# Final feed-forward activation transposes moved from TensorE to DMA, with weight turns issued directly after quantisation and the last loop re-staged

A Trainium2 kernel in Tile, reviewed for correctness before it was run.

## The reference

~~~python
import numpy as np
import jax
import jax.numpy as jnp
def _softmax(x, axis=-1):
    return jax.nn.softmax(x, axis=axis)
def _gelu(x):
    return jax.nn.gelu(x, approximate=True)
def _silu(x):
    return jax.nn.silu(x)
def _sigmoid(x):
    return jax.nn.sigmoid(x)
def _layernorm(x, axis=-1, eps=1e-05):
    m = jnp.mean(x, axis=axis, keepdims=True)
    v = jnp.var(x, axis=axis, keepdims=True)
    return (x - m) / jnp.sqrt(v + eps)
def _scatter_add(tgt, idx, src, axis=0):
    return tgt.at[idx].add(src)
def _segment_sum(src, seg, n):
    return jax.ops.segment_sum(src, seg, n)
kernel_name = 'mk_xattn_ffn_d2_seqx_r4_85f874'
def setup_inputs(seed: int=0):
    np.random.seed(seed)
    _w = jnp.asarray
    def _rec_inputs():
        import jax
        import jax.numpy as jnp
        _rk = jax.random.key(seed)
        x = 7.22e-05 + 1 * jax.random.normal(jax.random.fold_in(_rk, 1), (8, 100, 512), jnp.float32)
        _lenS = 100 - jax.random.randint(jax.random.fold_in(_rk, 7), (8,), 0, max(1, 100 // 4) + 1, jnp.int32)
        _lenS2 = 361 - jax.random.randint(jax.random.fold_in(_rk, 8), (8,), 0, max(1, 361 // 4) + 1, jnp.int32)
        _ctx_512P = jax.random.normal(jax.random.fold_in(_rk, 11), (8, 16, 128), jnp.float32)
        _ctx_512c = jax.random.dirichlet(jax.random.fold_in(_rk, 511), 0.3 * jnp.ones((16,), jnp.float32), (8, 361))
        _ctx_512t = jnp.einsum('bsk,bkd->bsd', _ctx_512c, _ctx_512P)
        _ctx_512t = _ctx_512t * jax.lax.rsqrt(jnp.mean(jnp.square(_ctx_512t)) + 1e-12) * 0.953939
        ctx_512 = -0.000514642 + 1.00011 * (_ctx_512t + 0.3 * jax.random.normal(jax.random.fold_in(_rk, 611), (8, 361, 128), jnp.float32))
        return (x, ctx_512)
    x, ctx_512 = _rec_inputs()
    def _L0_xattn_setup():
        import jax, jax.numpy as jnp
        import numpy as np
        B, S, H, NH, L = (2, 512, 512, 16, 128)
        HD = H // NH
        key = jax.random.key(seed)
        k1, k2, k3, k4, k5 = jax.random.split(key, 5)
        scale = 0.02
        return {'q': jax.random.normal(k1, (B, S, H), dtype=jnp.float32), 'latent_kv': jax.random.normal(k2, (B, S, L), dtype=jnp.float32), 'Wq': jax.random.normal(k3, (H, H), dtype=jnp.float32) * scale, 'Wkv_expand': jax.random.normal(k4, (2 * H, L), dtype=jnp.float32) * scale, 'Wout': jax.random.normal(k5, (H, H), dtype=jnp.float32) * scale}
    _L0_xattn_all = _L0_xattn_setup()
    _L0_xattn_in = {k: v for k, v in _L0_xattn_all.items() if k in ('Wq', 'Wkv_expand', 'Wout')}
    del _L0_xattn_all
    def _L0_ffn_setup():
        import jax, jax.numpy as jnp
        import numpy as np
        TOP_K = 2
        key = jax.random.key(seed)
        ks = jax.random.split(key, 5)
        B, T, D, E, H = (4, 512, 512, 8, 352)
        s = 1.0 / np.sqrt(D)
        sh = 1.0 / np.sqrt(H)
        return {'x': jax.random.normal(ks[0], (B, T, D), dtype=jnp.float32), 'Wg': jax.random.normal(ks[1], (E, D), dtype=jnp.float32) * s, 'W1': jax.random.normal(ks[2], (E, H, D), dtype=jnp.float32) * s, 'W2': jax.random.normal(ks[3], (E, H, D), dtype=jnp.float32) * s, 'W3': jax.random.normal(ks[4], (E, D, H), dtype=jnp.float32) * sh}
    _L0_ffn_all = _L0_ffn_setup()
    _L0_ffn_in = {k: v for k, v in _L0_ffn_all.items() if k in ('Wg', 'W1', 'W2', 'W3')}
    del _L0_ffn_all
    def _L1_xattn_setup():
        import jax, jax.numpy as jnp
        import numpy as np
        B, S, L = (2, 256, 256)
        DIM_Q, H, K, D_C, D_CQ, R = (512, 16, 128, 128, 384, 64)
        def _rope_tables(seq_len, dim, dtype):
            inv_freq = 1.0 / 10000.0 ** (jnp.arange(0, dim, 2, dtype=dtype) / dim)
            t = jnp.arange(seq_len, dtype=dtype)
            freqs = t[:, None] * inv_freq[None, :]
            sin = jnp.repeat(jnp.sin(freqs), 2, axis=-1)
            cos = jnp.repeat(jnp.cos(freqs), 2, axis=-1)
            return (sin, cos)
        def _rotate_half(x):
            h = x.shape[-1] // 2
            return jnp.concatenate([-x[..., h:], x[..., :h]], axis=-1)
        key = jax.random.key(seed)
        ks = jax.random.split(key, 8)
        s_in = 1.0 / np.sqrt(DIM_Q)
        s_k = 1.0 / np.sqrt(K)
        s_cq = 1.0 / np.sqrt(D_CQ)
        s_c = 1.0 / np.sqrt(D_C)
        return {'hidden_q': jax.random.normal(ks[0], (B, S, DIM_Q), jnp.float32), 'kv_c': jax.random.normal(ks[1], (B, L, D_C), jnp.float32), 'Wq': jax.random.normal(ks[2], (H * K, DIM_Q), jnp.float32) * s_in, 'w_kc_q': jax.random.normal(ks[3], (H, K, D_CQ), jnp.float32) * s_k, 'w_kc_kv': jax.random.normal(ks[4], (H, K, D_C), jnp.float32) * s_k, 'W_qr': jax.random.normal(ks[5], (H, D_CQ, R), jnp.float32) * s_cq / np.sqrt(R), 'W_kr': jax.random.normal(ks[6], (H, D_C, R), jnp.float32) * s_c, 'Wo': jax.random.normal(ks[7], (DIM_Q, H * K), jnp.float32) * s_k}
    _L1_xattn_all = _L1_xattn_setup()
    _L1_xattn_in = {k: v for k, v in _L1_xattn_all.items() if k in ('Wq', 'w_kc_q', 'w_kc_kv', 'W_qr', 'W_kr', 'Wo')}
    del _L1_xattn_all
    def _L1_ffn_setup():
        import jax, jax.numpy as jnp
        import numpy as np
        QMAX = 127.0
        EPS = 1e-08
        def _quant_dequant(v, axis):
            scale = jnp.max(jnp.abs(v), axis=axis, keepdims=True) / QMAX
            scale = jnp.maximum(scale, EPS)
            q = jnp.clip(jnp.round(v / scale), -QMAX, QMAX)
            return q * scale
        def _ste(v, axis):
            return v + jax.lax.stop_gradient(_quant_dequant(v, axis) - v)
        key = jax.random.key(seed)
        k1, k2, k3 = jax.random.split(key, 3)
        H, I = (512, 1408)
        x = jax.random.normal(k1, (4, 512, H), dtype=jnp.float32)
        w_gate_up = jax.random.normal(k2, (2 * I, H), dtype=jnp.float32) * H ** (-0.5)
        w_down = jax.random.normal(k3, (H, I), dtype=jnp.float32) * I ** (-0.5)
        return {'x': x, 'w_gate_up': w_gate_up, 'w_down': w_down}
    _L1_ffn_all = _L1_ffn_setup()
    _L1_ffn_in = {k: v for k, v in _L1_ffn_all.items() if k in ('w_gate_up', 'w_down')}
    del _L1_ffn_all
    return {'x': x, 'ctx_512': ctx_512, 'L0_xattn_Wq': _L0_xattn_in['Wq'], 'L0_xattn_Wkv_expand': _L0_xattn_in['Wkv_expand'], 'L0_xattn_Wout': _L0_xattn_in['Wout'], 'L0_ffn_Wg': _L0_ffn_in['Wg'], 'L0_ffn_W1': _L0_ffn_in['W1'], 'L0_ffn_W2': _L0_ffn_in['W2'], 'L0_ffn_W3': _L0_ffn_in['W3'], 'L1_xattn_Wq': _L1_xattn_in['Wq'], 'L1_xattn_w_kc_q': _L1_xattn_in['w_kc_q'], 'L1_xattn_w_kc_kv': _L1_xattn_in['w_kc_kv'], 'L1_xattn_W_qr': _L1_xattn_in['W_qr'], 'L1_xattn_W_kr': _L1_xattn_in['W_kr'], 'L1_xattn_Wo': _L1_xattn_in['Wo'], 'L1_ffn_w_gate_up': _L1_ffn_in['w_gate_up'], 'L1_ffn_w_down': _L1_ffn_in['w_down']}
def reference(x, ctx_512, L0_xattn_Wq, L0_xattn_Wkv_expand, L0_xattn_Wout, L0_ffn_Wg, L0_ffn_W1, L0_ffn_W2, L0_ffn_W3, L1_xattn_Wq, L1_xattn_w_kc_q, L1_xattn_w_kc_kv, L1_xattn_W_qr, L1_xattn_W_kr, L1_xattn_Wo, L1_ffn_w_gate_up, L1_ffn_w_down):
    import jax
    import jax.numpy as jnp
    def _L0_xattn_ref(q, latent_kv, Wq, Wkv_expand, Wout):
        import jax, jax.numpy as jnp
        import numpy as np
        B, S, H, NH, L = (2, 512, 512, 16, 128)
        HD = H // NH
        b, sq, _ = q.shape
        sk = latent_kv.shape[1]
        qp = q @ Wq.T
        kv = latent_kv @ Wkv_expand.T
        k, v = jnp.split(kv, 2, axis=-1)
        qh = qp.reshape(b, sq, NH, HD).transpose(0, 2, 1, 3)
        kh = k.reshape(b, sk, NH, HD).transpose(0, 2, 1, 3)
        vh = v.reshape(b, sk, NH, HD).transpose(0, 2, 1, 3)
        inv_sqrt_d = 1.0 / jnp.sqrt(jnp.float32(HD))
        scores = jnp.einsum('bhqd,bhkd->bhqk', qh, kh) * inv_sqrt_d
        causal = jnp.tril(jnp.ones((sq, sk), dtype=bool))
        scores = jnp.where(causal, scores, jnp.finfo(scores.dtype).min)
        attn = jax.nn.softmax(scores, axis=-1)
        out = jnp.einsum('bhqk,bhkd->bhqd', attn, vh)
        out = out.transpose(0, 2, 1, 3).reshape(b, sq, H)
        return out @ Wout.T
    def _L0_ffn_ref(x, Wg, W1, W2, W3):
        import jax, jax.numpy as jnp
        import numpy as np
        TOP_K = 2
        E = Wg.shape[0]
        scores = jnp.einsum('btd,ed->bte', x, Wg)
        topk_s, topk_i = jax.lax.top_k(scores, TOP_K)
        probs = jax.nn.softmax(topk_s, axis=-1)
        onehot = (topk_i[..., None] == jnp.arange(E)).astype(x.dtype)
        w = jnp.einsum('btk,btke->bte', probs, onehot)
        y = jnp.zeros_like(x)
        for e in range(E):
            h = jax.nn.silu(jnp.einsum('btd,hd->bth', x, W1[e])) * jnp.einsum('btd,hd->bth', x, W2[e])
            y = y + w[..., e:e + 1] * jnp.einsum('bth,dh->btd', h, W3[e])
        return y
    def _L1_xattn_ref(hidden_q, kv_c, Wq, w_kc_q, w_kc_kv, W_qr, W_kr, Wo):
        import jax, jax.numpy as jnp
        import numpy as np
        B, S, L = (2, 256, 256)
        DIM_Q, H, K, D_C, D_CQ, R = (512, 16, 128, 128, 384, 64)
        def _rope_tables(seq_len, dim, dtype):
            inv_freq = 1.0 / 10000.0 ** (jnp.arange(0, dim, 2, dtype=dtype) / dim)
            t = jnp.arange(seq_len, dtype=dtype)
            freqs = t[:, None] * inv_freq[None, :]
            sin = jnp.repeat(jnp.sin(freqs), 2, axis=-1)
            cos = jnp.repeat(jnp.cos(freqs), 2, axis=-1)
            return (sin, cos)
        def _rotate_half(x):
            h = x.shape[-1] // 2
            return jnp.concatenate([-x[..., h:], x[..., :h]], axis=-1)
        b, s, _ = hidden_q.shape
        l = kv_c.shape[1]
        q_hk = (hidden_q @ Wq.T).reshape(b, s, H, K)
        q_big = jnp.einsum('bshk,hkq->bshq', q_hk, w_kc_q)
        sin, cos = _rope_tables(l, D_C, kv_c.dtype)
        kv_rope = kv_c * cos[None] + _rotate_half(kv_c) * sin[None]
        q_r = jnp.einsum('bshq,hqr->bhsr', q_big, W_qr)
        k_r = jnp.einsum('bld,hdr->bhlr', kv_rope, W_kr)
        scores = jnp.einsum('bhsr,bhlr->bhsl', q_r, k_r)
        attn = jax.nn.softmax(scores, axis=-1)
        ctx_c = jnp.einsum('bhsl,bld->bhsd', attn, kv_rope)
        ctx_lat = jnp.einsum('bhsd,hkd->bshk', ctx_c, w_kc_kv)
        out = ctx_lat.reshape(b, s, H * K) @ Wo.T
        return out
    def _L1_ffn_ref(x, w_gate_up, w_down):
        import jax, jax.numpy as jnp
        import numpy as np
        QMAX = 127.0
        EPS = 1e-08
        def _quant_dequant(v, axis):
            scale = jnp.max(jnp.abs(v), axis=axis, keepdims=True) / QMAX
            scale = jnp.maximum(scale, EPS)
            q = jnp.clip(jnp.round(v / scale), -QMAX, QMAX)
            return q * scale
        def _ste(v, axis):
            return v + jax.lax.stop_gradient(_quant_dequant(v, axis) - v)
        I = w_down.shape[1]
        xq = _ste(x, axis=-1)
        w1q = _ste(w_gate_up, axis=-1)
        gate_up = jnp.einsum('bsh,oh->bso', xq, w1q)
        gate, up = (gate_up[..., :I], gate_up[..., I:])
        h = jax.nn.silu(gate) * up
        hq = _ste(h, axis=-1)
        w2q = _ste(w_down, axis=-1)
        return jnp.einsum('bsi,oi->bso', hq, w2q)
    x = x + _L0_xattn_ref(_layernorm(x, axis=-1), ctx_512, L0_xattn_Wq, L0_xattn_Wkv_expand, L0_xattn_Wout)
    x = x + _L0_ffn_ref(_layernorm(x, axis=-1), L0_ffn_Wg, L0_ffn_W1, L0_ffn_W2, L0_ffn_W3)
    x = x + _L1_xattn_ref(_layernorm(x, axis=-1), ctx_512, L1_xattn_Wq, L1_xattn_w_kc_q, L1_xattn_w_kc_kv, L1_xattn_W_qr, L1_xattn_W_kr, L1_xattn_Wo)
    x = x + _L1_ffn_ref(_layernorm(x, axis=-1), L1_ffn_w_gate_up, L1_ffn_w_down)
    return x
_drawn_inputs = setup_inputs
def setup_inputs(seed=0):
    import zlib
    import numpy as np
    out = dict(_drawn_inputs(seed))
    spreads = {}
    factors = {'L0_xattn_Wq': 4.658}
    for name, (base, spread) in spreads.items():
        noise = np.random.default_rng([zlib.crc32(name.encode()), seed]).standard_normal(out[name].shape)
        drawn = base * np.exp(spread * noise) if base else spread * noise
        out[name] = jnp.asarray(drawn.astype(out[name].dtype))
    for name, factor in factors.items():
        out[name] = (out[name] * factor).astype(out[name].dtype)
    return out
~~~

## The kernel before

This version passed the check below.

Parts that the change does not touch are left out, as marked.

~~~python
import math
from contextlib import ExitStack
import numpy as np
import concourse.bass as bass
import concourse.tile as tile
from concourse import mybir
from concourse.bass import ds, ts
from concourse.masks import make_identity
from concourse._compat import with_exitstack
F32 = mybir.dt.float32
BF16 = mybir.dt.bfloat16
I32 = mybir.dt.int32
AF = mybir.ActivationFunctionType
ALU = mybir.AluOpType
AX = mybir.AxisListType
P = 128
B, S, D = 8, 100, 512
N = B * S
L, DC = 361, 128
KC = D // P
NT = (N + P - 1) // P
ROWS = [min(P, N - t * P) for t in range(NT)]
HALF = N // 2
NH0, HD0 = 16, 32
NE, HE = 8, 352
CAP = 256
W = D + 4
NR = NT * P
HCH = [(0, 128), (128, 128), (256, 96)]
NH1, R1, CQ = 16, 64, 384
LC, LP = 3, 121
NI = 1408
OT, IT = 2 * NI // P, NI // P
LN_EPS = 1e-5
QMAX, QEPS = 127.0, 1e-8
RND = 1.5 * 2.0**23
NEG = -1e30
# ... lines 38 to 45 left out
):
    nc = tc.nc
    def open_pool(name, bufs=1, side="left"):
        guard = tc.tile_pool(name=name, bufs=bufs, side=side)
        pool = guard.__enter__()
        return pool, lambda: guard.__exit__(None, None, None)
    psum = ctx.enter_context(tc.tile_pool(name="psum", bufs=8, space=bass.MemoryType.PSUM))
    keep = ctx.enter_context(tc.tile_pool(name="keep", bufs=1))
    small = ctx.enter_context(tc.tile_pool(name="small", bufs=4))
    rows = ctx.enter_context(tc.tile_pool(name="rows", bufs=2))
    def bank(dtype=F32):
        cols = 512 if dtype == F32 else 1024
        return psum.tile([P, cols], dtype, tag="bank", name="bank")
    turn = [0]
    def evacuate(dst, src):
        turn[0] += 1
        if turn[0] % 2:
            nc.vector.tensor_copy(dst, src)
        else:
            nc.scalar.copy(dst, src)
    ident = keep.tile([P, P], F32, tag="ident", name="ident")
    make_identity(nc, ident)
    ident_bf = keep.tile([P, P], BF16, tag="ident_bf", name="ident_bf")
    nc.vector.tensor_copy(ident_bf, ident)
    ln_eps = keep.tile([P, 1], F32, tag="ln_eps", name="ln_eps")
    nc.vector.memset(ln_eps, LN_EPS)
    SB = NE * CAP // P
# ... lines 73 to 75 left out
    xs = [keep.tile([P, D], F32, tag=f"x{t}", name=f"x{t}") for t in range(NT)]
    def layernorm(t, xn=None):
        r = ROWS[t]
        stats = small.tile([P, 6], F32, tag="stats", name="stats")
        nc.vector.bn_stats(stats[:r], xs[t][:r])
        mv = small.tile([P, 2], F32, tag="mv", name="mv")
        nc.vector.bn_aggr(mv[:r], stats[:r])
        sd = small.tile([P, 1], F32, tag="sd", name="sd")
        nc.scalar.activation(sd[:r], mv[:r, 1:2], AF.Sqrt, bias=ln_eps[:r])
        rstd = small.tile([P, 1], F32, tag="rstd", name="rstd")
        nc.vector.reciprocal(rstd[:r], sd[:r])
        if xn is None:
            xn = rows.tile([P, D], F32, tag="xn", name="xn")
# ... lines 89 to 93 left out
        for t, r in enumerate(ROWS):
            xn = layernorm(t)
            pt = bank().rearrange("p (c q) -> p c q", c=KC)
            for c in range(KC):
                nc.tensor.transpose(pt[:, c, :r], xn[:r, ts(c, P)], ident[:r, :r])
            evacuate(xnT[:, :, ds(t * P, r)], pt[:, :, :r])
    def quantise(v, q, scale, tmp, r, n):
        amax = small.tile([P, 1], F32, tag="amax", name="amax")
        nc.vector.tensor_reduce(amax[:r], v, AX.X, ALU.max, apply_absolute_value=True)
        nc.vector.tensor_scalar(scale, amax[:r], 1.0 / QMAX, QEPS, ALU.mult, ALU.max)
        inv = small.tile([P, 1], F32, tag="inv", name="inv")
        nc.vector.reciprocal(inv[:r], scale)
        nc.vector.tensor_scalar(tmp, v, inv[:r], RND, ALU.mult, ALU.add)
        nc.vector.tensor_scalar(q, tmp, RND, None, ALU.subtract)
    fold, close_fold = open_pool("fold", side="right")
    ate, close_ate = open_pool("attn0_early", side="right")
    at, close_at = open_pool("attn0")
    atw, close_atw = open_pool("attn0w", bufs=2)
    zeros = at.tile([P, D], F32, tag="zeros", name="zeros")
    nc.gpsimd.memset(zeros, 0.0)
    nobody = at.tile([P, SB, W - D], F32, tag="nobody", name="nobody")
    nc.gpsimd.memset(nobody, 0.0)
    nc.gpsimd.iota(
        nobody[:, :, 3].rearrange("p (e i) -> p e i", e=NE), pattern=[[0, NE], [P, CAP // P]],
        base=NR, channel_multiplier=1, allow_small_or_imprecise_dtypes=True,
    )
    ctx0 = ate.tile([P, B, S], F32, tag="ctx0", name="ctx0")
    wkv_sb = ate.tile([P, 2 * D], F32, tag="wkv", name="wkv_sb")
    wq_sb = ate.tile([P, KC, D], F32, tag="wq", name="wq_sb")
    xnT = ate.tile([P, KC, N], F32, tag="xnT", name="xnT0")
    wout_sb = at.tile([P, KC, D], F32, tag="wout", name="wout_sb")
# ... lines 125 to 145 left out
    mask = at.tile([S, 4, S], BF16, tag="mask", name="mask")
# ... lines 147 to 151 left out
    kT = at.tile([P, KC, N], F32, tag="kT", name="kT")
    oT = at.tile([P, KC, N], F32, tag="oT", name="oT")
    mv0 = at.tile([P, NT, 2], F32, tag="mv0", name="mv0")
    nc.gpsimd.memset(mv0, 1.0)
    sd0 = at.tile([P, NT], F32, tag="sd0", name="sd0")
    rstd0 = at.tile([P, NT], F32, tag="rstd0", name="rstd0")
    mvs = keep.tile([P, NT, 2], F32, tag="mvs", name="mvs")
# ... lines 159 to 171 left out
    def token_stats(mvs, t0, t1):
        for t in range(t0, t1):
            r = ROWS[t]
            stats = small.tile([P, 6], F32, tag="stats", name="stats")
# ... lines 176 to 180 left out
    def token_norm(t):
        r = ROWS[t]
        xn = ate.tile([P, D], F32, tag="xn0", name=f"xn0_{t}", bufs=NT)
# ... lines 184 to 193 left out
    def queries0(b, n, parts=(0, 1)):
        per = 4 // n
        if parts[0] == 0:
            qT = atw.tile([P, KC, n * S], F32, tag=f"qT{n}", name=f"qT{b}")
# ... lines 198 to 213 left out
    def context_values(b):
        pv = bank()
        nc.tensor.matmul(pv[:S], ctx0[:, b, :], wkv_sb[:, D:], start=True, stop=True)
        v = atw.tile([S, D], F32, tag="v", name=f"v{b}", bufs=4)
        nc.scalar.copy(v, pv[:S])
        return v
    def attn0_scores(b, qT):
# ... lines 221 to 233 left out
        s = atw.tile([S, NH0, S], F32, tag="s", name=f"s{b}")
        mx = atw.tile([S, NH0], F32, tag="mx", name="mx")
        sm = atw.tile([S, NH0], F32, tag="sm", name="sm")
        return sc, s, mx, sm
    def less_max(sc, s, mx, j):
        rows4 = sc[j][:S, : 4 * S].rearrange("p (g k) -> p g k", g=4)
        nc.vector.tensor_reduce(mx[:, ts(j, 4)], rows4, AX.X, ALU.max)
        nc.vector.tensor_tensor(
            s[:, ts(j, 4), :], rows4,
# ... lines 243 to 246 left out
    def shares(s, sm, half):
        part = s[:, ts(half, 8), :]
        nc.vector.tensor_reduce(sm[:, ts(half, 8)], part, AX.X, ALU.add)
        rs = atw.tile([S, 8], F32, tag="rs", name="rs")
        nc.vector.reciprocal(rs, sm[:, ts(half, 8)])
        nc.gpsimd.tensor_tensor(part, part, rs.unsqueeze(2).to_broadcast([S, 8, S]), ALU.mult)
    def weights_columns(s):
        pT = atw.tile([S, NH0, S], F32, tag="pT", name="pT")
# ... lines 255 to 262 left out
    def attn0_values(b, v, pT):
        po = bank()
        for g in range(4):
            for j in range(4):
                nc.tensor.matmul(
                    po[ds(HD0 * j, HD0), ts(g, S)], v[:, ts(4 * g + j, HD0)],
                    pT[:, 4 * j + g, :], start=True, stop=True,
                )
        nc.scalar.copy(
            oT[:, :, ts(b, S)], po[:, : KC * S].rearrange("p (c q) -> p c q", c=KC)
        )
    QD = D // 4
    def project_part(t, po, lhs, rhs, chunks, c0, c1):
        r = ROWS[t]
        for c in range(c0, c1):
            if r == P:
                nc.tensor.matmul(
                    po[:, :D], lhs[:, c, ds(t * P, r)], rhs[:, c, :],
                    start=(c == 0), stop=(c == chunks - 1),
                )
                continue
            for j in range(4):
                nc.tensor.matmul(
                    po[ds(r * j, r), :QD], lhs[:, c, ds(t * P, r)], rhs[:, c, ts(j, QD)],
                    start=(c == 0), stop=(c == chunks - 1),
                )
    def project_add(t, po):
        r = ROWS[t]
        if r == P:
            nc.vector.tensor_tensor(xs[t], po[:, :D], xs[t], ALU.add)
            return
        for j in range(4):
            cols = xs[t][:r, ts(j, QD)]
            nc.vector.tensor_tensor(cols, po[ds(r * j, r), :QD], cols, ALU.add)
    def project_tile(t, lhs, rhs, chunks):
        po = bank()
        project_part(t, po, lhs, rhs, chunks, 0, chunks)
        project_add(t, po)
    queries_of, halves_of, soft, vals, xn0 = {}, {}, {}, {}, {}
    def first_norm(t0, t1):
# ... lines 303 to 309 left out
    def take_columns(*tiles):
        for t in tiles:
            token_columns(t, xn0.pop(t))
    def begin(b):
        soft[b] = attn0_scores(b, queries_of.pop(b))
        for j in range(2):
            less_max(*soft[b][:3], j)
    def first_half(b, between=lambda: None):
        _, s, mx, sm = soft[b]
        exponentials(s, 0)
# ... lines 320 to 322 left out
        less_max(*soft[b][:3], 3)
    def second_half(b, between=lambda: None):
        _, s, _, sm = soft[b]
        exponentials(s, 1)
        between()
        shares(s, sm, 1)
    def columns_of_weights(b):
        return weights_columns(soft.pop(b)[1])
    def finish_batch(b, pT):
        attn0_values(b, vals.pop(b), pT)
    for _ in range(2):
        nc.tensor.matmul(bank()[:, :384], zeros[:, :P], zeros[:, :384], start=True, stop=True)
# ... lines 335 to 355 left out
    for b in range(2, 6):
# ... lines 357 to 367 left out
        elif b == 5:
            queries0(6, 2, (1,))
            take_values(6, 7)
        else:
            take_columns(*{2: (4,), 4: (5, 6)}[b])
        if b < 4:
            project_tile(b - 2, oT, wout_sb, KC)
    close_ate()
    ew, close_ew = open_pool("ew", bufs=2, side="right")
    def load_expert(e):
        a = ew.tile([P, KC, HE], F32, tag="w1", name=f"w1_{e}")
        nc.sync.dma_start(a, w1[e].rearrange("(c p) h -> p c h", p=P))
        b = ew.tile([P, KC, HE], F32, tag="w2", name=f"w2_{e}")
        nc.sync.dma_start(b, w2[e].rearrange("(c p) h -> p c h", p=P))
        c = ew.tile([P, 3, D], F32, tag="w3", name=f"w3_{e}")
        for m, (m0, mr) in enumerate(HCH):
            nc.sync.dma_start(c[:mr, m, :], w3[e, ds(m0, mr), :])
        return a, b, c
    fw, close_fw = open_pool("fold_in", bufs=2, side="right")
    wqf = fold.tile([P, KC, NH1 * R1], F32, tag="wqf", name="wqf")
    gp, close_gp = open_pool("gate", side="right")
    GC = P // KC
    wg_sb = gp.tile([P, KC, GC], F32, tag="wg", name="wg_sb")
    nc.gpsimd.memset(wg_sb, 0.0)
    nc.sync.dma_start(wg_sb[:, :, :NE], wg.rearrange("(c p) e -> p c e", p=P))
    add_up = gp.tile([P, NE], F32, tag="add_up", name="add_up")
# ... lines 394 to 397 left out
    def gate_tile(tag, dtype=F32):
        return gp.tile([P, NT, NE], dtype, tag=tag, name=tag)
    def gate_col(tag, dtype=F32):
        return gp.tile([P, NT], dtype, tag=tag, name=tag)
# ... lines 402 to 406 left out
    before = gp.tile([P, P], BF16, tag="before", name="before")
# ... lines 408 to 412 left out
    ones_bf = gp.tile([P, P], BF16, tag="ones_bf", name="ones_bf")
    nc.gpsimd.memset(ones_bf, 1.0)
    spill = gp.tile([P, 2, NT], F32, tag="spill", name="spill")
# ... lines 416 to 419 left out
    x_all = gp.tile([P, NT, W], F32, tag="x_all", name="x_all")
# ... lines 421 to 447 left out
    def gate_columns(t0, t1):
        xT = at.tile([P, KC, (t1 - t0) * P], F32, tag=f"gT{t0}", name=f"gT{t0}")
        for t in range(t0, t1):
            r = ROWS[t]
            pt = bank().rearrange("p (c q) -> p c q", c=KC)
            for c in range(KC):
                nc.tensor.transpose(pt[:, c, :r], x_all[:r, t, ts(c, P)], ident[:r, :r])
            dst = xT[:, :, ds((t - t0) * P, r)]
            if (t - t0) % 2:
                nc.vector.tensor_copy(dst, pt[:, :, :r])
            else:
                nc.scalar.copy(dst, pt[:, :, :r])
        return xT
    def gate_scores(t0, t1, xT):
        n = sum(ROWS[t0:t1])
        parts = at.tile([P, n], F32, tag=f"parts{t0}", name=f"parts{t0}")
# ... lines 464 to 484 left out
    def rank_choices(t0, t1):
# ... lines 486 to 492 left out
        for k in range(2):
            m, top, hot = ms[k], tops[k], hots[k]
            nc.vector.tensor_reduce(m[:, g], s[:, g, :], AX.X, ALU.max)
            nc.vector.tensor_tensor(cand[:, g, :], s[:, g, :], over_experts(m), ALU.is_equal)
            nc.vector.tensor_tensor(cand[:, g, :], cand[:, g, :], rank[:, g, :], ALU.mult)
            nc.vector.tensor_reduce(top[:, g], cand[:, g, :], AX.X, ALU.max)
            nc.vector.tensor_tensor(hot[:, g, :], rank[:, g, :], over_experts(top), ALU.is_equal)
            if k == 1:
# ... lines 501 to 507 left out
        for r, c0, c1 in ((P, t0, full), (ROWS[-1], full, t1)):
            if c0 < c1:
                nc.vector.tensor_tensor(
                    both[:r, c0:c1, :], hots[0][:r, c0:c1, :], hots[1][:r, c0:c1, :], ALU.add
                )
        for t in range(max(t0, 1), t1):
            nc.vector.tensor_tensor(
                earlier[:, t, :], earlier[:, t - 1, :], both[:, t - 1, :], ALU.add
            )
        nc.vector.tensor_scalar(p1[:, g], p2[:, g], 1.0, None, ALU.add)
        nc.vector.reciprocal(p1[:, g], p1[:, g])
        nc.vector.tensor_tensor(p2[:, g], p2[:, g], p1[:, g], ALU.mult)
        nc.vector.tensor_tensor(x_all[:, g, D], p1[:, g], p2[:, g], ALU.subtract)
    def give_slots(t0, t1):
# ... lines 522 to 543 left out
        for t in range(t0, t1):
            r = ROWS[t]
            for k in range(2):
                d = nc.gpsimd.indirect_dma_start(
                    out=x_slot,
                    out_offset=bass.IndirectOffsetOnAxis(ap=to_i[k][:r, t : t + 1], axis=0),
                    in_=x_all[:r, t, :], in_offset=None,
                )
                tc.declare_no_dep(
# ... lines 553 to 555 left out
    def fold_load(i):
        wq_p = fw.tile([P, 2, D], F32, tag="wq_p", name=f"wq_p{i}")
        nc.sync.dma_start(wq_p, wq1[ds(2 * i * P, 2 * P), :].rearrange("(j p) d -> p j d", p=P))
        kq_p = fw.tile([P, 2, CQ // P, P], F32, tag="kq_p", name=f"kq_p{i}")
        qr_p = fw.tile([P, 2, CQ // P, R1], F32, tag="qr_p", name=f"qr_p{i}")
# ... lines 561 to 564 left out
    def fold_first(i, wq_p, kq_p, qr_p):
# ... lines 566 to 572 left out
        a_p = fw.tile([P, 2 * R1], F32, tag="a_p", name=f"a_p{i}")
        nc.scalar.copy(a_p, pa[:, : 2 * R1])
        return i, wq_p, a_p
    def fold_second(i, wq_p, a_p):
# ... lines 577 to 581 left out
        f_p = fw.tile([P, D], F32, tag="f_p", name=f"f_p{i}")
# ... lines 583 to 589 left out
    def fold_pair(i):
        fold_third(*fold_second(*fold_first(*fold_load(i))))
    pairs_left = list(range(2, NH1 // 2))
    loaded = [fold_load(0), fold_load(1)]
    begin(6)
    po = bank()
    project_part(2, po, oT, wout_sb, KC, 0, 2)
    pT = columns_of_weights(5)
    first_half(6)
    finish_batch(5, pT)
    second_half(6, lambda: token_stats(mvs, 0, 1))
    project_part(2, po, oT, wout_sb, KC, 2, KC)
    project_add(2, po)
    begin(7)
    po = bank()
    project_part(3, po, oT, wout_sb, KC, 0, 2)
    pT = columns_of_weights(6)
    first_half(7)
    finish_batch(6, pT)
    second_half(7, lambda: token_stats(mvs, 1, 2))
    nc.scalar.activation(sd0[:, 0:1], ln_eps, AF.Sqrt)
    project_part(3, po, oT, wout_sb, KC, 2, KC)
    project_add(3, po)
    token_stats(mvs, 2, 4)
    token_scales(mvs, sd_all, rstd_all, 0, 4)
# ... lines 615 to 626 left out
    gate_scores(0, 5, xT)
    po = bank()
    project_part(5, po, oT, wout_sb, KC, 0, KC)
    rank_choices(0, 5)
    give_slots(0, 5)
    part = fold_first(*loaded.pop(0))
    project_add(5, po)
    token_stats(mvs, 5, 6)
    token_scales(mvs, sd_all, rstd_all, 5, 7)
    nc.scalar.activation(sd0[:, 0:1], ln_eps, AF.Exp)
    for t in range(5, 7):
        gate_norm(t)
    part = fold_second(*part)
    xT = gate_columns(5, 7)
    fold_third(*part)
    gate_scores(5, 7, xT)
    part = fold_first(*loaded.pop(0))
    rank_choices(5, 7)
    give_slots(5, 7)
    part = fold_second(*part)
    pn = bank()
    for t in range(NT):
# ... lines 649 to 651 left out
    most = small.tile([P, 1], F32, tag="most", name="most")
    nc.vector.tensor_reduce(most, pn[:, :NE], AX.X, ALU.max)
    spilt = gp.tile([P, 1], I32, tag="spilt", name="spilt")
    nc.vector.tensor_scalar(spilt, most, float(CAP), None, ALU.is_gt)
    for n in range(2):
        loaded.append(fold_load(pairs_left.pop(0)))
    following = fold_first(*loaded.pop(0))
    fold_third(*part)
    fold_third(*fold_second(*following))
    close_atw()
    close_at()
    qw, close_qw = open_pool("qw")
    w1q = qw.tile([P, KC, 2 * NI], BF16, tag="w1q", name="w1q")
    w2q = qw.tile([P, IT, D], BF16, tag="w2q", name="w2q")
    sw = qw.tile([P, OT + KC], F32, tag="sw", name="sw")
    wkr_sb = qw.tile([P, NH1 // 2, DC], F32, tag="wkr", name="wkr_sb")
    cos_sb = qw.tile([LP, LC, DC], F32, tag="cos", name="cos_sb")
    sin_sb = qw.tile([LP, LC, DC], F32, tag="sin", name="sin_sb")
    nc.sync.dma_start(wkr_sb, wkr)
    nc.sync.dma_start(cos_sb, rope_cos)
    nc.sync.dma_start(sin_sb, rope_sin)
    def load_gate_up(n):
        w = qin.tile([P, D], F32, tag="gu", name=f"gu{n}", bufs=GB)
        nc.sync.dma_start(w, wgu[ts(n, P), :])
        return n, w
    def load_down(n):
        w = qin.tile([P, NI], F32, tag="dn", name=f"dn{n}", bufs=1)
        nc.sync.dma_start(w, wdn[ts(n, P), :])
        return n, w
    def quantise_gate_up(n, w):
        q = qin.tile([P, D], BF16, tag="gu_q", name=f"gu_q{n}", bufs=GB)
        quantise(w, q, sw[:, n : n + 1], w, P, D)
        return n, q
    def turn_gate_up(n, q):
        nc.sync.dma_start_transpose(w1q[:, :, ts(n, P)], q)
    def transpose_hidden(q, r, dst):
        for i0, cnt in ((0, 8), (8, IT - 8)):
            pt = bank(BF16).rearrange("p (c q) -> p c q", c=8)
            for i in range(cnt):
                nc.tensor.transpose(pt[:, i, :r], q[:r, ts(i0 + i, P)], ident_bf[:r, :r])
            evacuate(dst[:, ds(i0, cnt), :], pt[:, :cnt, :r])
    def quantise_down(n, w):
        q = qin.tile([P, NI], BF16, tag="dn_q", name=f"dn_q{n}", bufs=1)
        quantise(w, q, sw[:, OT + n : OT + n + 1], w, P, NI)
        return n, q
    def turn_down(n, q):
        nc.sync.dma_start_transpose(w2q[:, :, ts(n, P)], q)
    qin, close_qin = open_pool("weights_in")
    slot_rows, close_slot_rows = open_pool("slot_rows", bufs=2)
    gate_up_left = list(range(OT))
    HC = CAP // P
    GB = 3
    gate_up_in = [load_gate_up(gate_up_left.pop(0)) for _ in range(GB)]
    down_in = load_down(0)
    def quantise_next(turns):
        if gate_up_in:
            turns.append(quantise_gate_up(*gate_up_in.pop(0)))
            if gate_up_left:
                gate_up_in.append(load_gate_up(gate_up_left.pop(0)))
    turns = []
    for _ in range(GB):
        quantise_next(turns)
    in_order.__exit__(None, None, None)
    spills = nc.values_load(spilt[0:1, 0:1], min_val=0, max_val=1)
    with tc.If(spills > 0, preferred_fallthrough_block=False):
        sp, close_sp = open_pool("spill", side="right")
        wts = sp.tile([P, NT, NE], F32, tag="wts", name="wts")
        for k in range(2):
            nc.vector.scalar_tensor_tensor(
                probs[k], slot1[k], 0.0, probs[k], ALU.is_equal, ALU.mult
            )
            nc.vector.tensor_tensor(
                hots[k], hots[k], probs[k].unsqueeze(2).to_broadcast([P, NT, NE]), ALU.mult
            )
        nc.vector.tensor_tensor(wts, hots[0], hots[1], ALU.add)
        for t in range(NT):
            nc.vector.memset(xs[t], 0.0)
        for e in range(NE):
            c3 = sp.tile([P, 3, D], F32, tag="sp3", name=f"sp3_{e}")
            for m, (m0, mr) in enumerate(HCH):
                nc.sync.dma_start(c3[:mr, m, :], w3[e, ds(m0, mr), :])
            for t, r in enumerate(ROWS):
# ... lines 734 to 738 left out
                xT = sp.tile([P, KC, P], F32, tag="spx", name=f"spx{e}_{t}")
                nc.scalar.copy(xT[:, :, :r], pt[:, :, :r])
                hT = sp.tile([P, 3, P], F32, tag="sph", name=f"sph{e}_{t}")
                for m, (m0, mr) in enumerate(HCH):
                    pw = bank()
                    for j, w in enumerate((w1, w2)):
                        a = sp.tile([P, KC, P], F32, tag=f"sp{j}", name=f"sp{j}_{e}_{t}_{m}")
# ... lines 746 to 753 left out
                    s = sp.tile([P, P], F32, tag="sps", name="sps")
# ... lines 755 to 766 left out
        row = sp.tile([P, NT], I32, tag="row", name="row")
        nc.gpsimd.iota(row, pattern=[[P, NT]], base=0, channel_multiplier=1)
        for t, r in enumerate(ROWS):
            nc.gpsimd.indirect_dma_start(
                out=x_acc, out_offset=bass.IndirectOffsetOnAxis(ap=row[:r, t : t + 1], axis=0),
                in_=xs[t][:r], in_offset=None, compute_op=ALU.add,
            )
        close_sp()
    close_gp()
    ff, close_ff = open_pool("ffn0")
    ffw, close_ffw = open_pool("ffn0w", bufs=2)
    def fetch(e):
        got = []
        for i in range(HC):
            xg = slot_rows.tile([P, W], F32, tag="row", name=f"xg{e}_{i}", bufs=4)
            d = nc.sync.dma_start(xg, x_slot[ds(1 + e * CAP + i * P, P), :])
            got.append((xg, d.ins))
        return got
    def choices(e, got):
        gates = []
        for i, (xg, _) in enumerate(got):
            one = ffw.tile([P, 1], F32, tag="one", name=f"one{e}_{i}", bufs=4)
            nc.vector.tensor_scalar(one, xg[:, D + 2 : D + 3], float(NE - e), None, ALU.is_equal)
            gate = ffw.tile([P, 1], F32, tag="gate", name=f"gate{e}_{i}", bufs=4)
            nc.vector.scalar_tensor_tensor(
                gate, xg[:, D : D + 1], one, xg[:, D + 1 : D + 2], ALU.mult, ALU.add
            )
            place = small.tile([P, 1], I32, tag="place", name=f"place{e}_{i}")
            nc.vector.tensor_copy(place, xg[:, D + 3 :])
            gates.append((gate, place))
        return gates
    def columns_of(e, got):
        xgT = ffw.tile([P, KC, CAP], F32, tag="xgT", name=f"xgT{e}")
        for i in range(HC):
# ... lines 801 to 803 left out
            if i % 2:
                nc.vector.tensor_copy(xgT[:, :, ts(i, P)], pt)
            else:
                nc.scalar.copy(xgT[:, :, ts(i, P)], pt)
        return xgT
    wo_in = {}
    def load_wo(i0, n):
        for i in range(i0, i0 + n):
            m = i % 3
            if m < 2:
                w = ew.tile([P, KC, HE], F32, tag=f"w{m + 1}", name=f"wo{i}")
                w = w.rearrange("p c h -> p (c h)")
            else:
                w = ew.tile([P, 3, D], F32, tag="w3", name=f"wo{i}")
# ... lines 818 to 833 left out
    for e in range(NE):
        w1_e, w2_e, w3_e = experts.pop(e)
        xgT = turned
        hT = ffw.tile([P, 3, CAP], F32, tag="hT", name=f"hT{e}")
        def gate_and_up(m):
            m0, mr = HCH[m]
            pw = bank()
            for j, w in enumerate((w1_e, w2_e)):
                for c in range(KC):
                    nc.tensor.matmul(
                        pw[:mr, ts(j, CAP)], w[:, c, ds(m0, mr)], xgT[:, c, :],
                        start=(c == 0), stop=(c == KC - 1),
                    )
            s = ffw.tile([P, CAP], F32, tag="silu", name="silu")
            nc.scalar.activation(s[:mr], pw[:mr, :CAP], AF.Silu)
            nc.vector.tensor_tensor(hT[:mr, m, :], s[:mr], pw[:mr, CAP:], ALU.mult)
        slots.pop(e)
        if e + 2 < NE:
            slots[e + 2] = fetch(e + 2)
        part, following = None, []
        gate_and_up(0)
        if loaded:
            part = fold_first(*loaded.pop(0))
            if pairs_left:
                loaded.append(fold_load(pairs_left.pop(0)))
        for t in turns:
            turn_gate_up(*t)
        quantise_next(following)
        quantise_next(following)
        if e:
            if wide:
                turn_down(*wide)
        gate_and_up(1)
        if part:
            part = fold_second(*part)
        wide = None
        if e < KC:
            wide = quantise_down(*down_in)
            if e + 1 < KC:
                down_in = load_down(e + 1)
        gate_and_up(2)
        quantise_next(following)
        turns = following
        if e + 2 < NE:
            experts[e + 2] = load_expert(e + 2)
        else:
            load_wo(3 * (e + 2 - NE), 3)
        if part:
            fold_third(*part)
        if e + 1 < NE:
            turned = columns_of(e + 1, slots[e + 1])
            gates_next = choices(e + 1, slots[e + 1])
        py = [bank() for _ in range(HC)]
        down = [(m, i) for m in range(len(HCH)) for i in range(HC)]
        if e == NE - 1:
            down.sort(key=lambda a: a[1])
        for m, i in down:
# ... lines 891 to 894 left out
        for i in range(HC):
            gate, place = gates[i]
            y = rows.tile([P, D], F32, tag="xn", name=f"y{e}_{i}")
            if i % 2:
                nc.vector.tensor_scalar(y, py[i], gate, None, ALU.mult)
            else:
                nc.scalar.activation(y, py[i], AF.Copy, scale=gate)
            d = nc.gpsimd.indirect_dma_start(
                out=x_acc, out_offset=bass.IndirectOffsetOnAxis(ap=place[:, 0:1], axis=0),
                in_=y, in_offset=None, compute_op=ALU.add,
            )
            tc.declare_no_dep(
# ... lines 907 to 912 left out
    swT = ff.tile([OT + KC, P], F32, tag="swT", name="swT")
    nc.scalar.copy(swT, pt[: OT + KC, :P])
    nc.sync.dma_start(scale_row, swT)
    behind_slots.__exit__(None, None, None)
    close_ffw()
    close_ff()
    close_slot_rows()
    close_qin()
    for t, r in enumerate(ROWS):
        nc.sync.dma_start(xs[t][:r], x_acc[ds(t * P, r), :])
    vo, close_vo = open_pool("wvo")
    wvo = vo.tile([P, NH1, D], F32, tag="wvo", name="wvo")
    def value_weights(i):
        w = wo_in.pop(i)
        for j in range(2):
            pw = bank()
            nc.tensor.matmul(pw[:, :D], w[:, j, D:], w[:, j, :D], start=True, stop=True)
            if j or i > 5:
                nc.scalar.copy(wvo[:, 2 * i + j, :], pw[:, :D])
            else:
                nc.vector.tensor_copy(wvo[:, 2 * i + j, :], pw[:, :D])
        if i + 6 < NH1 // 2:
            load_wo(i + 6, 1)
    nc.scalar.activation(most, ln_eps, AF.Sqrt)
# ... lines 937 to 939 left out
    value_weights(6)
    normed.append(layernorm(1))
    value_weights(7)
    close_fw()
    close_ew()
    a1, close_a1 = open_pool("attn1")
    kvp, close_kvp = open_pool("context", bufs=2)
    xp, close_xp = open_pool("attn1_x", bufs=2, side="right")
    ctxT = a1.tile([P, NH1, N], F32, tag="ctxT", name="ctxT")
    qr = ctxT[:, NH1 // 2 :, :]
    def context_rows(b):
        kv = kvp.tile([LP, LC, DC], F32, tag="kv", name=f"kv{b}", bufs=1)
        for c in range(LC):
            nc.sync.dma_start(kv[:, c, :], ctx_n[b, ds(c * (LP - 1), LP), :])
        rot = kvp.tile([LP, LC, DC], F32, tag="rot", name=f"rot{b}", bufs=1)
        half = DC // 2
        kvr = kvp.tile([LP, LC, DC], F32, tag="kvr", name=f"kvr{b}")
# ... lines 957 to 966 left out
    def context_columns(b, kvr):
# ... lines 968 to 970 left out
        kvT = kvp.tile([P, L], F32, tag="kvT", name=f"kvT{b}")
# ... lines 972 to 976 left out
    def token_rows(t):
        r = ROWS[t]
        xn = normed.pop(0) if normed else layernorm(t)
        pt = bank().rearrange("p (c q) -> p c q", c=KC)
        for c in range(KC):
            nc.tensor.transpose(pt[:, c, :r], xn[:r, ts(c, P)], ident[:r, :r])
        xT = xp.tile([P, KC, P], F32, tag="xT", name=f"xT2_{t}")
# ... lines 984 to 986 left out
    for t, r in enumerate(ROWS):
        xT = xT_next
        for p0 in range(0, NH1 // 2, 4):
            pq = bank().rearrange("p (i q) -> p i q", i=4)
            for i in range(4):
# ... lines 992 to 998 left out
            evacuate(qr[:, ds(p0, 4), ds(t * P, r)], pq[:, :, :r])
    in_order.__exit__(None, None, None)
    kvr, steps = context_rows(0)
    for step in steps:
# ... lines 1003 to 1005 left out
    close_fold()
    a1w, close_a1w = open_pool("attn1w", bufs=2)
    HP = NH1 // 2
    BROWS = NH1 * S
    BTILES = [(k, min(P, BROWS - k)) for k in range(0, BROWS, P)]
    VC = 4 * S
    def queries(b):
        qe = a1w.tile([P, 2, HP * S], F32, tag="qe", name=f"qe{b}")
# ... lines 1014 to 1024 left out
    def scores(qe, kvT, k0, r, odd):
        ps = bank()
        nc.tensor.matmul(ps[:r, :L], qe[:, ds(k0, r)], kvT, start=True, stop=True)
        nm = small.tile([P, 1], F32, tag="nm", name="nm")
        nc.vector.tensor_reduce(nm[:r], ps[:r, :L], AX.X, ALU.max, negate=True)
        e = a1w.tile([P, L], F32, tag="e", name="e", bufs=4)
        sm = small.tile([P, 1], F32, tag="sm1", name="sm1")
        nc.scalar.activation(e[:r], ps[:r, :L], AF.Exp, bias=nm[:r], accum_out=sm[:r])
        rs = small.tile([P, 1], F32, tag="rs1", name="rs1")
        nc.vector.reciprocal(rs[:r], sm[:r])
        (nc.vector if odd else nc.gpsimd).tensor_scalar_mul(e[:r], e[:r], rs[:r])
        return e
    def weights_transposed(e, pT, k0, r):
# ... lines 1038 to 1041 left out
    def values(b, j, kvr, pT):
# ... lines 1043 to 1047 left out
        evacuate(
            ctxT.rearrange("p (i a) q -> p i a q", a=2)[:, ts(j % 2, 4), j // 2, ts(b, S)],
            pc[:, :VC].rearrange("p (i q) -> p i q", i=4),
        )
    late, ready = [], []
    def drain(n):
        while len(late) > n:
            late.pop(0)()
    def behind(b, i, e, kvr, pT):
        k0, r = BTILES[i]
        weights_transposed(e, pT, k0, r)
        while ready:
            values(*ready.pop(0))
        for j in range(NH1 // 4):
            if k0 < (j + 1) * VC <= k0 + r:
                ready.append((b, j, kvr, pT))
    qe = queries(0)
    for b in range(B):
        more = b + 1 < B
        pT = a1w.tile([LP, LC, BROWS], F32, tag="pT", name=f"pT{b}")
        if more:
            kvr_next, steps = context_rows(b + 1)
        for i, (k0, r) in enumerate(BTILES):
            e = scores(qe, kvT, k0, r, i % 2)
            if more and i % 2 and steps:
                steps.pop(0)()
            late.append(lambda a=(b, i, e, kvr, pT): behind(*a))
            drain(3)
            if more and i == (8 if b else 2):
                qe_next = queries(b + 1)
            if more and i == 10:
# ... lines 1079 to 1081 left out
    drain(0)
    values(*ready.pop(0))
    close_a1w()
    close_kvp()
    f2, close_f2 = open_pool("ffn1")
    f2w, close_f2w = open_pool("ffn1w", bufs=2)
    swb = f2.tile([P, (OT + KC) * P], F32, tag="swb", name="swb")
    nc.sync.dma_start(
        swb, scale_row.rearrange("n p -> (n p)").unsqueeze(0).to_broadcast([P, (OT + KC) * P])
    )
    def quantised_rows(t):
        r = ROWS[t]
        xn = layernorm(t)
        q = f2w.tile([P, D], BF16, tag="xq", name="xq")
        sx = small.tile([P, 1], F32, tag="sx", name="sx")
        quantise(xn[:r], q[:r], sx[:r], xn[:r], r, D)
        return sx, q
    def columns_of_rows(t, xq):
        r = ROWS[t]
        pt = bank(BF16).rearrange("p (c q) -> p c q", c=8)
        for c in range(KC):
            nc.tensor.transpose(pt[:, c, :r], xq[:r, ts(c, P)], ident_bf[:r, :r])
        xqT = f2w.tile([P, KC, P], BF16, tag="xqT", name="xqT")
        nc.scalar.copy(xqT[:, :, :r], pt[:, :KC, :r])
        return xqT
    def hidden(t, sx, xqT):
        r = ROWS[t]
        hid = f2w.tile([P, NI], F32, tag="hid", name="hid")
        for c0 in range(0, NI, 512):
            n = min(512, NI - c0)
            pg, pu = bank(), bank()
            for pw, off in ((pg, c0), (pu, NI + c0)):
                for c in range(KC):
                    nc.tensor.matmul(
                        pw[:r, :n], xqT[:, c, :r], w1q[:, c, ds(off, n)],
                        start=(c == 0), stop=(c == KC - 1),
                    )
            g = f2w.tile([P, 512], F32, tag="g", name="g")
            nc.vector.scalar_tensor_tensor(
                g[:r, :n], pg[:r, :n], sx[:r], swb[:r, ds(c0, n)], ALU.mult, ALU.mult
            )
            nc.scalar.activation(g[:r, :n], g[:r, :n], AF.Silu)
            u = f2w.tile([P, 512], F32, tag="u", name="u")
            nc.vector.scalar_tensor_tensor(
                u[:r, :n], pu[:r, :n], sx[:r], swb[:r, ds(NI + c0, n)], ALU.mult, ALU.mult
            )
            nc.gpsimd.tensor_tensor(hid[:r, ds(c0, n)], g[:r, :n], u[:r, :n], ALU.mult)
        q = f2w.tile([P, NI], BF16, tag="hq", name="hq")
        sh = small.tile([P, 1], F32, tag="sh", name="sh")
        quantise(hid[:r], q[:r], sh[:r], hid[:r], r, NI)
        return q, sh
    def columns_of_hidden(t, q):
        r = ROWS[t]
        hqT = f2w.tile([P, IT, P], BF16, tag="hqT", name="hqT", bufs=4)
        transpose_hidden(q, r, hqT[:, :, :r])
        return hqT
    def down(t, hqT, sh):
        r = ROWS[t]
        pd = bank()
        for i in range(IT):
            nc.tensor.matmul(
                pd[:r, :D], hqT[:, i, :r], w2q[:, i, :], start=(i == 0), stop=(i == IT - 1)
            )
        y = f2w.tile([P, D], F32, tag="y", name="y")
        nc.vector.scalar_tensor_tensor(
            y[:r], pd[:r, :D], sh[:r], swb[:r, OT * P :], ALU.mult, ALU.mult
        )
        nc.vector.tensor_tensor(y[:r], y[:r], xs[t][:r], ALU.add)
        nc.sync.dma_start(out[ds(t * P, r), :], y[:r])
    rows_q, hidden_q, hidden_T = {}, {}, []
    def finish(kept):
        while len(hidden_T) > kept:
            down(*hidden_T.pop(0))
    order = [NT - 1, *range(NT - 1)]
    for k in range(NT + 2):
        last = order[k - 1] if 1 <= k <= NT else None
        if k < NT:
            po = bank()
            lead = NH1 if k == 1 else 5
            project_part(order[k], po, ctxT, wvo, NH1, 0, lead)
        if k >= 2:
            t = order[k - 2]
            q, sh = hidden_q.pop(t)
            hidden_T.append((t, columns_of_hidden(t, q), sh))
        if k == NT:
            finish(2)
        if last is not None:
            sx, xq = rows_q.pop(last)
            xqT = columns_of_rows(last, xq)
            if k < NT:
                project_part(order[k], po, ctxT, wvo, NH1, lead, max(lead, 9))
            hidden_q[last] = hidden(last, sx, xqT)
        if k < NT:
            project_part(order[k], po, ctxT, wvo, NH1, lead if k == 0 else max(lead, 9), NH1)
            project_add(order[k], po)
            rows_q[order[k]] = quantised_rows(order[k])
        finish(3 if k < NT else 0)
    close_f2w()
    close_f2()
    close_a1()
    close_vo()
    close_qw()
def _rope_tables():
    f = np.float32
    inv_freq = (f(1.0) / f(10000.0) ** (np.arange(0, DC, 2, dtype=f) / f(DC))).astype(f)
    freqs = np.arange(L, dtype=f)[:, None] * inv_freq[None, :]
    sin = np.repeat(np.sin(freqs), 2, axis=-1).astype(f)
    cos = np.repeat(np.cos(freqs), 2, axis=-1).astype(f)
    sin[:, : DC // 2] *= -1
    tables = []
    for a in (cos, sin):
        chunks = np.stack([a[c * (LP - 1) : c * (LP - 1) + LP] for c in range(LC)], axis=1)
        chunks[0, 1:] = 0
        tables.append(np.ascontiguousarray(chunks))
    return tables
def kernel(**inputs):
# ... lines 1198 to 1201 left out
    ordered = [
# ... lines 1203 to 1216 left out
        ("wqr", a["L1_xattn_W_qr"]),
        ("wkr", a["L1_xattn_W_kr"].reshape(NH1 // 2, 2, DC, R1).transpose(1, 3, 0, 2).reshape(P, NH1 // 2, DC)),
        ("wkckv", a["L1_xattn_w_kc_kv"]),
        ("wo1", a["L1_xattn_Wo"].T),
# ... lines 1221 to 1225 left out
    for name, v in ordered:
        v = np.ascontiguousarray(v)
        arrays[f"in_{name}"] = v
        args.append(
            nc.dram_tensor(f"in_{name}", v.shape, mybir.dt.from_np(v.dtype), kind="ExternalInput").ap()
        )
    out = nc.dram_tensor("out_y", (N, D), F32, kind="ExternalOutput").ap()
# ... lines 1233 to 1237 left out
~~~

## The change

The change takes the bf16 transposes of the last feed-forward layer off TensorE and out of PSUM. All row tiles except the last are turned by SBUF-to-SBUF DMA transposes on the sync queue; the last tile stays on TensorE because nothing is left to hide the DMA latency. The loop starts each turn first and covers it with eleven chunks of the next output projection. Weight turns are now issued as soon as a weight block is quantised, which removes the `turns`, `following` and `wide` bookkeeping.

~~~diff
--- before.py
+++ after.py
@@ -104,8 +104,10 @@
         inv = small.tile([P, 1], F32, tag="inv", name="inv")
         nc.vector.reciprocal(inv[:r], scale)
         nc.vector.tensor_scalar(tmp, v, inv[:r], RND, ALU.mult, ALU.add)
         nc.vector.tensor_scalar(q, tmp, RND, None, ALU.subtract)
+    def turn_by_dma(dst, q):
+        nc.sync.dma_start_transpose(dst, q)
     fold, close_fold = open_pool("fold", side="right")
     ate, close_ate = open_pool("attn0_early", side="right")
     at, close_at = open_pool("attn0")
     atw, close_atw = open_pool("attn0w", bufs=2)
@@ -682,9 +684,9 @@
         q = qin.tile([P, D], BF16, tag="gu_q", name=f"gu_q{n}", bufs=GB)
         quantise(w, q, sw[:, n : n + 1], w, P, D)
         return n, q
     def turn_gate_up(n, q):
-        nc.sync.dma_start_transpose(w1q[:, :, ts(n, P)], q)
+        turn_by_dma(w1q[:, :, ts(n, P)], q)
     def transpose_hidden(q, r, dst):
         for i0, cnt in ((0, 8), (8, IT - 8)):
             pt = bank(BF16).rearrange("p (c q) -> p c q", c=8)
             for i in range(cnt):
@@ -694,24 +696,23 @@
         q = qin.tile([P, NI], BF16, tag="dn_q", name=f"dn_q{n}", bufs=1)
         quantise(w, q, sw[:, OT + n : OT + n + 1], w, P, NI)
         return n, q
     def turn_down(n, q):
-        nc.sync.dma_start_transpose(w2q[:, :, ts(n, P)], q)
+        turn_by_dma(w2q[:, :, ts(n, P)], q)
     qin, close_qin = open_pool("weights_in")
     slot_rows, close_slot_rows = open_pool("slot_rows", bufs=2)
     gate_up_left = list(range(OT))
     HC = CAP // P
     GB = 3
     gate_up_in = [load_gate_up(gate_up_left.pop(0)) for _ in range(GB)]
     down_in = load_down(0)
-    def quantise_next(turns):
+    def quantise_next():
         if gate_up_in:
-            turns.append(quantise_gate_up(*gate_up_in.pop(0)))
+            turn_gate_up(*quantise_gate_up(*gate_up_in.pop(0)))
             if gate_up_left:
                 gate_up_in.append(load_gate_up(gate_up_left.pop(0)))
-    turns = []
     for _ in range(GB):
-        quantise_next(turns)
+        quantise_next()
     in_order.__exit__(None, None, None)
     spills = nc.values_load(spilt[0:1, 0:1], min_val=0, max_val=1)
     with tc.If(spills > 0, preferred_fallthrough_block=False):
         sp, close_sp = open_pool("spill", side="right")
@@ -849,32 +850,25 @@
             nc.vector.tensor_tensor(hT[:mr, m, :], s[:mr], pw[:mr, CAP:], ALU.mult)
         slots.pop(e)
         if e + 2 < NE:
             slots[e + 2] = fetch(e + 2)
-        part, following = None, []
+        part = None
         gate_and_up(0)
         if loaded:
             part = fold_first(*loaded.pop(0))
             if pairs_left:
                 loaded.append(fold_load(pairs_left.pop(0)))
-        for t in turns:
-            turn_gate_up(*t)
-        quantise_next(following)
-        quantise_next(following)
-        if e:
-            if wide:
-                turn_down(*wide)
+        quantise_next()
+        quantise_next()
         gate_and_up(1)
         if part:
             part = fold_second(*part)
-        wide = None
         if e < KC:
-            wide = quantise_down(*down_in)
+            turn_down(*quantise_down(*down_in))
             if e + 1 < KC:
                 down_in = load_down(e + 1)
         gate_and_up(2)
-        quantise_next(following)
-        turns = following
+        quantise_next()
         if e + 2 < NE:
             experts[e + 2] = load_expert(e + 2)
         else:
             load_wo(3 * (e + 2 - NE), 3)
@@ -1097,12 +1091,15 @@
         quantise(xn[:r], q[:r], sx[:r], xn[:r], r, D)
         return sx, q
     def columns_of_rows(t, xq):
         r = ROWS[t]
+        xqT = f2w.tile([P, KC, P], BF16, tag="xqT", name="xqT")
+        if t != order[-1]:
+            turn_by_dma(xqT[:, :, :r], xq[:r])
+            return xqT
         pt = bank(BF16).rearrange("p (c q) -> p c q", c=8)
         for c in range(KC):
             nc.tensor.transpose(pt[:, c, :r], xq[:r, ts(c, P)], ident_bf[:r, :r])
-        xqT = f2w.tile([P, KC, P], BF16, tag="xqT", name="xqT")
         nc.scalar.copy(xqT[:, :, :r], pt[:, :KC, :r])
         return xqT
     def hidden(t, sx, xqT):
         r = ROWS[t]
@@ -1131,10 +1128,13 @@
         quantise(hid[:r], q[:r], sh[:r], hid[:r], r, NI)
         return q, sh
     def columns_of_hidden(t, q):
         r = ROWS[t]
-        hqT = f2w.tile([P, IT, P], BF16, tag="hqT", name="hqT", bufs=4)
-        transpose_hidden(q, r, hqT[:, :, :r])
+        hqT = f2w.tile([P, IT, P], BF16, tag="hqT", name="hqT", bufs=6)
+        if t != order[-1]:
+            turn_by_dma(hqT[:, :, :r], q[:r])
+        else:
+            transpose_hidden(q, r, hqT[:, :, :r])
         return hqT
     def down(t, hqT, sh):
         r = ROWS[t]
         pd = bank()
@@ -1154,28 +1154,32 @@
             down(*hidden_T.pop(0))
     order = [NT - 1, *range(NT - 1)]
     for k in range(NT + 2):
         last = order[k - 1] if 1 <= k <= NT else None
-        if k < NT:
-            po = bank()
-            lead = NH1 if k == 1 else 5
-            project_part(order[k], po, ctxT, wvo, NH1, 0, lead)
+        lead = NH1 if k == 1 else 11
+        if last is not None:
+            sx, xq = rows_q.pop(last)
+            if last != order[-1]:
+                xqT = columns_of_rows(last, xq)
         if k >= 2:
             t = order[k - 2]
             q, sh = hidden_q.pop(t)
-            hidden_T.append((t, columns_of_hidden(t, q), sh))
+            if t != order[-1]:
+                hidden_T.append((t, columns_of_hidden(t, q), sh))
+        if k < NT:
+            po = bank()
+            project_part(order[k], po, ctxT, wvo, NH1, 0, lead)
         if k == NT:
             finish(2)
+            xqT = columns_of_rows(last, xq)
         if last is not None:
-            sx, xq = rows_q.pop(last)
-            xqT = columns_of_rows(last, xq)
-            if k < NT:
-                project_part(order[k], po, ctxT, wvo, NH1, lead, max(lead, 9))
             hidden_q[last] = hidden(last, sx, xqT)
         if k < NT:
-            project_part(order[k], po, ctxT, wvo, NH1, lead if k == 0 else max(lead, 9), NH1)
+            project_part(order[k], po, ctxT, wvo, NH1, lead, NH1)
             project_add(order[k], po)
             rows_q[order[k]] = quantised_rows(order[k])
+        if k == NT + 1:
+            hidden_T.append((order[-1], columns_of_hidden(order[-1], q), sh))
         finish(3 if k < NT else 0)
     close_f2w()
     close_f2()
     close_a1()
~~~

## The check

The check is the build for the chip, then a run in the instruction-level simulator with its race detector on. The run must end, and the outputs must be finite and agree with the reference within bounds. The ways it can end:

A. it passes
B. a data race: two accesses to the same memory (SBUF, PSUM or DRAM) that nothing orders, a PSUM bank conflict among them
C. a semaphore race: a wait that different increments can meet, or an increment or clear that is not ordered with a wait and can change what the wait sees
D. deadlock or hang: instructions wait on each other for ever, whether the build finds the cycle, the simulator stops, or the run times out
E. NaN or inf turns up in an output or on the way
F. wrong values: finite, but they differ from the reference by more than the check allows
G. a read of memory that was never written or still holds another tile's data, or an access out of bounds
H. the build refuses the kernel: no space, an operand or instruction that the hardware rules do not allow, or a check of the builder such as low-precision accumulation
I. the chip stops the program with an error

## The review, before the run

**Transpose shapes (least trust).** `N = 800` gives six tiles of 128 rows and one of 32, and `order = [6, 0, 1, 2, 3, 4, 5]`. The 32-row tile therefore goes through DMA: `xq[:32]` is [32, 512] into [128, 4, 32], and `q[:32]` is [32, 1408] into [128, 11, 32]. The Trainium skill's DMA page asks for a 2-byte dtype, an SBUF destination, a partition count that is a multiple of 16, and 32-byte alignment. The tiles are bf16, 32 is a multiple of 16, chunk offsets are 256 bytes, and the slots of 1024 and 2816 bytes are multiples of 32. The passing kernel already uses the same form, `w1q[:, :, ts(n, P)]` from [128, 512] and `w2q[:, :, ts(n, P)]` from [128, 1408]. Only the 32-row source and the densely packed destination are new. The layout agrees with the TensorE path, which transposes `xq[:r, ts(c, P)]` into chunk `c`.

**Transpose streams.** Every DMA transpose is issued from `nc.sync`, so there is one transposing stream. The corruption case with two streams cannot arise.

**Loop trips.** Tile 6 is projected at k=0 and turned at k=1, and its hidden rows are turned at k=2. `hidden_T` reaches 4 entries at k=5 and k=6, and each time `finish(3)` removes one. At k=7 order[5] is appended, `finish(2)` leaves two, tile 5's columns go through TensorE, `hidden(5)` runs, and `finish(0)` empties the list. At k=8 `q, sh` are popped for tile 5, the late append follows, and `finish(0)` runs `down`. Each tile gets exactly one `hidden` and one `down`. `xqT` is always set before `hidden`. `order` is bound before either closure is called.

**Slots.** `sh` has 4 buffers. `sh` #5 is first written in `hidden` at k=5, before the `down` that frees #1 appears in the code. The old loop had the same order and built. `down(order[0])` does not depend on the blocked quantise. Its `pd` bank comes after the six `pg`/`pu` banks, which are evacuated before the scale is written. `hqT` now has 6 slots against at most 4 queued entries. `xq`, `xqT` and `hq` have 2 each, and every one is consumed within the next trip.

**PSUM.** `po` stays open across `hidden` as before. `project_part` covers chunks 0 to 11 and then 11 to 16; at k=1 it covers 0 to 16 and then nothing. `start` fires only at c=0 and `stop` only at c=15. The other groups use other banks.

**SBUF space.** `f2w` is 50176 bytes per partition with six `hqT`, and `swb` adds 13312, giving 63488. The region previously held `a1w` (about 56976) and `kvp` (about 9032), giving 66008 on the same left-hand base. The larger phase already fits.

**Weight turns.** `gu_q` has 3 slots, and three quantise-and-turn pairs run before `in_order` exits. The fourth write waits on turn 0, which is earlier in the code. `dn_q` has one slot: `quantise_down(e+1)` waits on `turn_down(e)`, also earlier. The count is 3 + 3·6 + 1 = 22 = `OT`, complete at e=6. The four down blocks finish at e=3. All edges point forward, so the sync queue may stall but cannot cycle. The first turns now precede `tc.If`, but `qw` is already open and that branch does not touch `w1q`.

**Ordering and uninitialised reads.** DMA reads and writes use tile access patterns, so Tile orders quantise → transpose → matmul and later slot reuse. The 32-row tile writes only columns `:32` of each chunk and `hidden` and `down` read only `:r`.

**Numerics.** Quantised values are integers up to 127, exact in bf16. The transposes move bits, and scales and accumulation order are unchanged.

The remaining doubt is whether the builder accepts the 32-row transpose, plus a possible reference to `turns` or `wide` in lines not shown. The counts above leave neither name any work after the loop.

A 80%, B 2%, C 1%, D 5%, E 1%, F 3%, G 2%, H 5%, I 1%

Forecast: A

## The result

The version passed the check.

## An earlier try

An earlier version of this change deadlocked:

~~~text
DeadlockException: Deadlock detected!
Tile sh_9337 (needed by I-9340, InstTensorScalarPtr from kernel.py::103) is waiting for a slot of tag 'sh' (without tag= or offset=, a tile's tag is its name) of pool 'small' (bufs=4); all of that tag's slots are held by sh_8946, sh_9040, sh_9139, sh_9238.
If the tiles on a line above must be live at the same time, raise bufs= for their tag or give some of them another tag.
  line 1237, in kernel: with tile.TileContext(nc) as tc:
~~~

From that version to this one:

~~~diff
--- before.py
+++ after.py
@@ -1173,19 +1173,19 @@
             xqT = columns_of_rows(last, xq)
         if last is not None:
             hidden_q[last] = hidden(last, sx, xqT)
         if k < NT:
             project_part(order[k], po, ctxT, wvo, NH1, lead, NH1)
             project_add(order[k], po)
             rows_q[order[k]] = quantised_rows(order[k])
         if k == NT + 1:
             hidden_T.append((order[-1], columns_of_hidden(order[-1], q), sh))
-        finish(4 if k < NT else 0)
+        finish(3 if k < NT else 0)
     close_f2w()
     close_f2()
     close_a1()
     close_vo()
     close_qw()
 def _rope_tables():
     f = np.float32
     inv_freq = (f(1.0) / f(10000.0) ** (np.arange(0, DC, 2, dtype=f) / f(DC))).astype(f)
     freqs = np.arange(L, dtype=f)[:, None] * inv_freq[None, :]
~~~

## Which parts matter

Each of these was run through the same check:

- the change without its part at lines 1135 to 1178 (from `hqT = f2w.tile([P, IT, P], BF16, tag="hqT", name="hqT", bufs=4)`) of the kernel before: passed the check

## Why

**The scale slots, where the earlier try deadlocked.** `sh` comes from `small`, so it has four slots. `hidden` writes one `sh` per trip from k=1, and `down` reads it last. Entries join `hidden_T` from k=2, so at the end of k=5 the list holds four and `finish(3 if k < NT else 0)` runs `down(order[0])`, the last reader of `sh` #1. The write of `sh` #5 stands in `hidden` at k=5, ahead of that `down` in code order. The waiter therefore precedes the code that frees its slot in this version too.

It resolves because `down(order[0])` needs nothing behind the blocked write. Its `hqT` was turned at k=2. `hidden` takes six `pg`/`pu` banks (1408 columns in pieces of 512, 512 and 384), and all are evacuated into `g` and `u` before the scale is written. Between that write and `pd` in code order stand the rest of that quantise, `project_part`, whose `po` is already open, `project_add` and `quantised_rows`; none takes a new bank. So `pd` is next in the order of the `bank` tag, and `down` runs ahead and frees `sh` #1. At k=6, `sh` #6 and `down(order[1])` repeat the pattern. At k=7, `finish(2)` runs before `hidden`, so the slot `sh` #7 needs comes earlier in the code.

**The small slip.** The earlier try differs by one number, `finish(4 if k < NT else 0)`. The first `down` then falls at the end of k=6, after the `hidden` of k=6 as well as that of k=5. The message names one waiting `sh` tile, four holders, and line 103, which is the scale write in `quantise`. That fits #5 waiting on #1 to #4.

The cycle can be read from the code as follows:
- The blocked scale holds up that quantise's `inv`.
- The `inv` of `quantised_rows(order[5])` is later in the same tag, so it cannot be written first.
- `xq` for that tile, its DMA turn and the `pg`/`pu` matmuls at k=6 are therefore never ready.
- `pd` of `down(order[0])` follows those banks in tag order, so `sh` #1 is never freed.

The message confirms the waiter, the tag and the holders; the links between them are derived. `hqT` with `bufs=6` would have held a fifth entry; `sh` would not.

**DMA turns of activations.** Quantise at k-1, turn at k, and matmul after the turn are ordered by Tile through the tiles `xq`, `xqT`, `q` and `hqT`. Only `:r` columns are written and only `:r` columns are read. The run without the part from the `hqT` line through the loop also passed. It shows that `columns_of_rows` by DMA, the 32-row tile included, and the direct weight turns hold with the old loop. The 32-row turn of `q[:r]` is exercised by the full version.

**Weight turns.** `gu_q` has three slots and `dn_q` one. Each turn stands directly after its quantise and before the next writer of its slot. Three at the start and three per expert up to the 22nd cover `OT`; four `down` blocks cover `KC`.

**Projection groups.** Chunks 0 to `lead` and `lead` to 16 meet without gap or overlap, so for each output region `start` at 0 and `stop` at 15 each fire once. Unequal bounds would drop or repeat chunks.

**Not settled.** Whether `finish(4 ...)` with more `sh` slots would build was not run, nor was `hqT` at four slots in the new loop. No run isolates the `hidden` turns from the loop re-staging.

## On a chip

The Trainium skill's DMA page reports silent corruption when two transposing streams are in flight together; the DMA transposes shown all go out on `nc.sync`, which is one stream, but some lines are left out. The 32-row turns meet that page's size and dtype limits, yet nothing shown ran them on a chip. Whether the turns are really hidden behind eleven chunks of projection is a timing question no run shown answers.

## The review in hindsight

The forecast was right. The step that decided it is the one on `sh`: it noticed that #5 is written "before the `down` that frees #1 appears in the code" and did not stop there, but showed that `down(order[0])` does not depend on the blocked quantise and that its bank comes behind six already evacuated ones. That is the place where the earlier try failed, and the same argument separates the two versions.

The real gap is margin. The review counted `hqT` as "6 slots against at most 4 queued entries" and moved on, without saying that `sh`, not `hqT`, limits the queue. Carrying the trip forward with one more entry kept would have put the `hidden` of k=6 before the first `down` and shown how thin the safety is. "The old loop had the same order and built" is weak support by itself, since the loop was re-staged; the bank argument is what carries the conclusion.

The named least-trusted place, the 32-row transpose, was sound. Its layout check against the TensorE path was the right one.

## What to carry to other kernels

When a loop keeps finished work in a queue, count every tile that each entry holds, including the small per-row scales, and not only the large buffer whose `bufs` was raised. If a tile's write stands before the code that frees its slot, list what lies between the two in code order: it resolves only if the freeing work needs no tile whose turn in its tag comes behind blocked work. Redo that count for every change of queue depth; here the version that kept 4 entries deadlocked and the one that keeps 3 passed.
